# A change to a kernel

A Trainium2 kernel in raw Bass. Each change is traced through the code before it is run; then its result is given, and at the end why.

## The inputs

From the reference program:

~~~python
kernel_name = 'mk_macaron_d2_jaxref_r8_55f65a'
~~~

The reference program's inputs, by name, type and shape:

~~~text
L0_attn_x: float32 [8, 256, 128]
L0_attn_W_q: float32 [128, 1024]
L0_attn_W_k: float32 [128, 1024]
L0_attn_W_v: float32 [128, 1024]
L0_attn_W_o: float32 [1024, 128]
L0_ffn_Wr: float32 [128, 8]
L0_ffn_norm_w: float32 [8, 128]
L0_ffn_Wg: float32 [8, 128, 256]
L0_ffn_Wu: float32 [8, 128, 256]
L0_ffn_Wd: float32 [8, 256, 128]
L0_ffn_f_norm: float32 [128]
L0_ffn_fWg: float32 [128, 64]
L0_ffn_fWu: float32 [128, 64]
L0_ffn_fWd: float32 [64, 128]
L1_attn_W_q: float32 [128, 128]
L1_attn_W_k: float32 [128, 128]
L1_attn_W_v: float32 [128, 128]
L1_attn_W_o: float32 [128, 128]
L1_ffn_gate_w: float32 [128, 8]
L1_ffn_gate_b: float32 [8]
L1_ffn_sh_w1: float32 [128, 512]
L1_ffn_sh_b1: float32 [512]
L1_ffn_sh_w2: float32 [512, 128]
L1_ffn_sh_b2: float32 [128]
L1_ffn_ew1: float32 [8, 128, 512]
L1_ffn_eb1: float32 [8, 512]
L1_ffn_ew2: float32 [8, 512, 128]
L1_ffn_eb2: float32 [8, 128]
~~~

## The kernel

This version passes the check below. Parts that the changes do not touch are left out, as marked.

~~~python
from contextlib import ExitStack
import concourse.bass as bass
from concourse import mybir
F32 = mybir.dt.float32
F32R = mybir.dt.float32r
BF16 = mybir.dt.bfloat16
ALU = mybir.AluOpType
ACT = mybir.ActivationFunctionType
AX = mybir.AxisListType
P = 128
NB, T = 8, 256
NT = NB * T // P
TOK = NB * T
W512 = 512
NC = TOK // W512
NE = 8
SEQ = NE + 1
CAP = 512
NM = 4
MISC = 8
LN_EPS = 1e-5
RMS_EPS = 1e-6
def layer_norm(nc, g, sb, sem, mixture, split=True):
    x, xr, PS = g["x"], g["xr"], g["PS"]
# ... lines 25 to 37 left out
    def pool_part(pool):
        pool.memset(eps_ln[:], LN_EPS).then_inc(s_eps, 1)
        pool.memset(eps_rms[:], RMS_EPS).then_inc(s_eps, 1)
    def act_part(act):
# ... lines 42 to 48 left out
        for k in range(NC):
            cols = slice(k * W512, (k + 1) * W512)
            act.wait_ge(s_tr, k + 1)
            act.activation(g["xT"][:, cols], PS[:, k, :], ACT.Copy).then_inc(s_xT, 1)
            if split:
                act.activation(g["xhi"][:, cols], PS[:, k, :], ACT.Copy).then_inc(s_xT, 1)
    def dve_part(dve):
        n = [0]
        def then(ins):
            n[0] += 1
            ins.then_inc(s_ln, 1)
            dve.wait_ge(s_ln, n[0])
# ... lines 61 to 64 left out
        dve.tensor_tensor(m2[:], st[:, :, 2], st[:, :, 5], ALU.add)
        then(dve.tensor_tensor(diff[:], st[:, :, 1], st[:, :, 4], ALU.subtract))
        then(dve.tensor_tensor(diff[:], diff[:], diff[:], ALU.mult))
        then(dve.scalar_tensor_tensor(out=m2[:], in0=diff[:], scalar=P / 4.0, in1=m2[:],
# ... lines 69 to 81 left out
        def low(k):
            cols = slice(k * W512, (k + 1) * W512)
            dve.wait_ge(s_xT, 2 * (k + 1))
            dve.tensor_tensor(g["xlo"][:, cols], g["xT"][:, cols], g["xhi"][:, cols].bitcast(F32),
                              ALU.subtract).then_inc(s_xlo, 1)
        for t in range(NT):
            dve.tensor_scalar(xr[:, t, :], x[:, t, :], mean[:, t:t + 1], row_scale[:, t:t + 1],
                              ALU.subtract, ALU.mult).then_inc(s_xr, 1)
            if split and t % 4 == 3 and t > 8:
                low(t // 4 - 2)
# ... lines 92 to 94 left out
    def pe_part(pe):
        for t in range(NT):
            pe.wait_ge(s_xr, t + 1)
            ins = pe.transpose(PS[:, t // 4, (t % 4) * P:(t % 4 + 1) * P], xr[:, t, :], g["ident"][:])
            if t % 4 == 3:
                ins.then_inc(s_tr, 1)
    return pool_part, act_part, dve_part, pe_part, rms, s_xT, s_xlo
def mixture_block(nc, g, tag, kind, weights):
    x, xr, PS = g["x"], g["xr"], g["PS"]
    A = kind == "A"
    NF = 2 if A else 4
    NF0 = 1 if A else 4
    QF = 2 if A else 1
    UP = NM * P
    WC = UP + NF * P + MISC
    LAST = SEQ - 1
    with ExitStack() as c:
        def sb(name, shape, dt=F32):
            return c.enter_context(nc.sbuf_tensor(f"{tag}_{name}", shape, dt))
        def sem(name):
            return g["sem"](f"{tag}_{name}")
# ... lines 116 to 129 left out
        wrow = [sb(f"wrow{i}", [P, TOK]) for i in range(3)]
        gate = [sb(f"gate{i}", [P, NF, W512]) for i in range(2)] if A else None
        hid = [sb(f"hid{i}", [P, NF, W512]) for i in range(2)]
        hhi = [sb(f"hhi{i}", [P, NF, W512], F32R) for i in range(2)]
        hlo = [sb(f"hlo{i}", [P, NF, W512], F32R) for i in range(2)]
        part = [sb(f"part{i}", [P, W512]) for i in range(2)]
        acc = sb("acc", [P, TOK])
        kept = sb("kept", [P, TOK])
# ... lines 138 to 165 left out
        SPLIT = 6 if A else 5
        n_first, n_second = (1, 2) if A else (2, 1)
        block = c.enter_context(nc.Block())
        def banks(n):
            return QF * feats(n)
        def feats(n):
            return 0 if isinstance(n, int) and n == 0 else NC * NF0 + (n - 1) * (NC * NF)
        def low(engine, n, k):
            first = isinstance(n, int) and n == 0
            nf = NF0 if first else NF
            if not (first and k < 2):
                engine.wait_ge(s_down, 4 * n + k - 1)
            for m in range(nf):
                engine.wait_ge(s_hhi if A else s_gelu, feats(n) + nf * k + m + 1)
                engine.tensor_tensor(hlo[k % 2][:, m, :], hid[k % 2][:, m, :], hhi[k % 2][:, m, :].bitcast(F32),
                                     ALU.subtract).then_inc(s_lo, 1)
        @block.sync
        def _(sp):
            def load(n, i):
                sp.dma_start(raw[i][:], weights[bass.ds(n, 1)].rearrange("a p c -> (a p) c")).then_inc(s_raw[i], 16)
            load(0, 0)
            load(1, 1)
            with sp.Fori(2, LAST, 2) as n:
                sp.wait_ge(s_down, 4 * n - 4)
                load(n, 0)
                sp.wait_ge(s_down, 4 * n)
                load(n + 1, 1)
            sp.wait_ge(s_down, 4 * LAST - 4)
            load(LAST, 0)
        @block.gpsimd
        def _(pool):
            one = g["ones"][:, 0:1]
            def split(n, i, reused):
                at = n * SPLIT
                pool.wait_ge(s_raw[i], 8 * n + (16 if i == 0 else 8))
                if reused:
# ... lines 202 to 214 left out
                pool.tensor_tensor(dnhi[i][:], dn, one.to_broadcast([P, NF * P]), ALU.mult).then_inc(s_split, 1)
                pool.wait_ge(s_split, at + SPLIT - 2)
                pool.tensor_tensor(uplo[i][:], src, uphi[i][:].bitcast(F32), ALU.subtract).then_inc(s_split, 1)
                pool.tensor_tensor(dnlo[i][:], dn, dnhi[i][:].bitcast(F32), ALU.subtract).then_inc(s_split, 1)
                if A:
                    pool.wait_ge(s_split, at + SPLIT - 1)
            def weigh_acc(k, cols):
                pool.wait_ge(s_part, 4 + k + 1)
                pool.wait_ge(s_rowc, k + 1)
                pool.tensor_tensor(acc[:, cols], acc[:, cols], wrow[1][:, cols], ALU.mult).then_inc(s_comb, 1)
            def add_kept(k, cols):
                pool.wait_ge(s_part, 4 + k + 1)
                pool.wait_ge(s_rowc, (8 if A else 0) + k + 1)
                pool.tensor_tensor(kept[:, cols], kept[:, cols], wrow[2 if A else 1][:, cols],
                                   ALU.mult).then_inc(s_comb, 1)
                if A:
                    pool.wait_ge(s_comb, 4 + 2 * k + 1)
                    pool.wait_ge(s_acc, 4 + k)
                else:
                    pool.wait_ge(s_comb, 2 * k + 1)
                pool.tensor_tensor(acc[:, cols], acc[:, cols], kept[:, cols], ALU.add).then_inc(s_comb, 1)
            def add_bias(k, cols):
                pool.wait_ge(s_rowc, 8 + k + 1)
                pool.wait_ge(s_acc, 4 + k)
                pool.tensor_tensor(acc[:, cols], acc[:, cols], wrow[2][:, cols], ALU.add).then_inc(s_comb, 1)
            def add_rows(k, cols):
                tiles = slice(4 * k, 4 * k + 4)
                by = (g["fscale"][:, tiles].unsqueeze(2) if A else half[:].unsqueeze(2)).to_broadcast([P, 4, P])
                pool.tensor_tensor(xr[:, tiles, :], xr[:, tiles, :], by, ALU.mult).then_inc(s_skip, 1)
                pool.wait_ge(s_skip, 2 * k + 1)
                pool.tensor_tensor(x[:, tiles, :], x[:, tiles, :], xr[:, tiles, :], ALU.add).then_inc(s_skip, 1)
            first_extra, second_extra = (weigh_acc, add_kept) if A else (add_kept, add_bias)
            def add(n, extra=None, count=0):
                for k in range(NC):
                    cols = slice(k * W512, (k + 1) * W512)
                    if extra:
                        extra(k, cols)
                    pool.wait_ge(s_part, 4 * n + k + 1)
                    if count:
                        pool.wait_ge(s_comb, (0 if n == 2 else 4 * n_first) + count * (k + 1))
                    if not (isinstance(n, int) and n == 2 and k == 0):
                        pool.wait_ge(s_acc, 4 * n - 8 + k)
                    pool.tensor_tensor(acc[:, cols], acc[:, cols], part[k % 2][:], ALU.add).then_inc(s_acc, 1)
# ... lines 258 to 278 left out
        def _(pe):
            def group(k):
                return slice(k * W512, (k + 1) * W512)
            def up(n, i, k):
                nf = NF0 if isinstance(n, int) and n == 0 else NF
# ... lines 284 to 301 left out
            def down(n, i, k):
                first = isinstance(n, int) and n == 0
                nf = NF0 if first else NF
                pe.wait_ge(s_lo, feats(n) + nf * (k + 1))
                if not (first and k < 2):
                    pe.wait_ge(s_part, 4 * n + k - 1)
                for f in range(nf):
                    w, bank = slice(f * P, (f + 1) * P), PS[:, k % 2, :]
                    pe.matmul(bank, dnhi[i][:, w], hhi[k % 2][:, f, :], start=f == 0, stop=False)
                    pe.matmul(bank, dnlo[i][:, w], hhi[k % 2][:, f, :], start=False, stop=False)
                    ins = pe.matmul(bank, dnhi[i][:, w], hlo[k % 2][:, f, :], start=False, stop=f == nf - 1)
                ins.then_inc(s_down, 1)
            def rows(at, which, reuse):
                for k in range(NC):
                    if reuse or k >= 2:
                        pe.wait_ge(s_rowc, at + k - 1)
                    pe.matmul(PS[:, 2 + k % 2, :], which[:], g["wT"][:, group(k)], start=True, stop=True).then_inc(s_row, 1)
            def one_pass(n, i):
                up(n, i, 0)
                down(n - 1, 1 - i, NC - 1)
                rows(4 * n, pick[i], True)
                for k in range(1, NC):
                    up(n, i, k)
                    down(n, i, k - 1)
# ... lines 326 to 387 left out
        def _(act):
            def copy_rows(at, i, reuse=False):
                if reuse:
                    act.wait_ge(s_part, at - 4)
                    if i == 1:
                        act.wait_ge(s_comb, 4 * n_first)
                for k in range(NC):
                    act.wait_ge(s_row, at + k + 1)
                    act.activation(wrow[i][:, k * W512:(k + 1) * W512], PS[:, 2 + k % 2, :], ACT.Copy).then_inc(s_rowc, 1)
            def step(n, i, k):
                first = isinstance(n, int) and n == 0
# ... lines 399 to 415 left out
                if A:
                    if not (first and k < 2):
                        act.wait_ge(s_down, 4 * n + k - 1)
                    for m in range(nf):
                        act.wait_ge(s_gu, feats(n) + nf * k + m + 1)
                        act.activation(hhi[k % 2][:, m, :], hid[k % 2][:, m, :], ACT.Copy).then_inc(s_hhi, 1)
            def one_pass(n, i):
                step(n, i, 0)
                copy_rows(4 * n, i, True)
                for k in range(1, NC):
                    step(n, i, k)
            act_norm(act)
            act.wait_ge(s_lmax, 1)
            act.activation(ex[:], lg[:], ACT.Exp).then_inc(s_ex, 1)
            for k in range(NC):
                step(0, 0, k)
            for k in range(NC):
                step(1, 1, k)
            for k in range(NC):
                act.wait_ge(s_wtr, k + 1)
                act.activation(g["wT"][:, k * W512:(k + 1) * W512], PS[0:32, 2 + k % 2, :], ACT.Copy).then_inc(s_wT, 1)
            step(2, 0, 0)
            copy_rows(0, 1)
            step(2, 0, 1)
            copy_rows(4, 0)
            step(2, 0, 2)
            copy_rows(8, 2)
            step(2, 0, 3)
            with act.Fori(3, LAST - 1, 2) as n:
                one_pass(n, 1)
                one_pass(n + 1, 0)
            one_pass(LAST - 1, 1)
            one_pass(LAST, 0)
        @block.vector
        def _(dve):
            n_rt = [0]
            def then(ins):
                n_rt[0] += 1
                ins.then_inc(s_rt, 1)
                dve.wait_ge(s_rt, n_rt[0])
            def over(a):
                return a.unsqueeze(2).to_broadcast([P, NT, NE])
            def route_logits():
                dve.wait_ge(s_logit, 1)
                logits = PS[:, 2, 0:NT * NE].rearrange("p (t e) -> p t e", e=NE)
                if A:
                    then(dve.tensor_tensor(lg[:], logits, over(rms[:]), ALU.mult))
                else:
                    gb = g["gate_b"][:].unsqueeze(1).to_broadcast([P, NT, NE])
                    then(dve.tensor_tensor(lg[:], logits, gb, ALU.add))
                then(dve.tensor_reduce(mx[:], lg[:], AX.X, ALU.max))
                dve.tensor_tensor(lg[:], lg[:], over(mx[:]), ALU.subtract).then_inc(s_lmax, 1)
            def route_softmax():
                dve.wait_ge(s_ex, 1)
                then(dve.tensor_reduce(sm[:], ex[:], AX.X, ALU.add))
                then(dve.reciprocal(rs[:], sm[:]))
                then(dve.tensor_tensor(pr[:], ex[:], over(rs[:]), ALU.mult))
            def route_top(i):
                left = pr if i == 0 else rank
                order = g["order"][:].unsqueeze(1).to_broadcast([P, NT, NE])
                then(dve.tensor_reduce(mx[:], left[:], AX.X, ALU.max))
                then(dve.tensor_tensor(tot[:], left[:], over(mx[:]), ALU.is_equal))
                then(dve.tensor_tensor(tot[:], tot[:], order, ALU.mult))
                then(dve.tensor_reduce(mx[:], tot[:], AX.X, ALU.max))
                if i == 0:
                    then(dve.tensor_tensor(top[:], tot[:], over(mx[:]), ALU.is_equal))
                    then(dve.scalar_tensor_tensor(out=rank[:], in0=top[:], scalar=-2.0, in1=pr[:],
                                                  op0=ALU.mult, op1=ALU.add))
                else:
                    then(dve.tensor_tensor(tot[:], tot[:], over(mx[:]), ALU.is_equal))
                    dve.tensor_tensor(sel[:], top[:], tot[:], ALU.add).then_inc(s_sel, 1)
            def route_chosen():
                dve.wait_ge(s_sel, 1)
                then(dve.tensor_tensor(pr[:], pr[:], sel[:], ALU.mult))
                then(dve.tensor_reduce(sm[:], pr[:], AX.X, ALU.add))
            def route_places():
                if not A:
                    return
                dve.wait_ge(s_cum, 2)
                cum = PS[:, 3, 0:NT * NE].rearrange("p (t e) -> p t e", e=NE)
                then(dve.tensor_copy(tot[:], PS[:, 3, NT * NE:2 * NT * NE].rearrange("p (t e) -> p t e", e=NE)))
                then(dve.tensor_tensor(rank[:], cum, tot[:], ALU.subtract))
                a, b = tot, tmp
                step = 1
                while step < NT:
                    dve.tensor_copy(b[:, 0:step, :], a[:, 0:step, :])
                    then(dve.tensor_tensor(b[:, step:, :], a[:, step:, :], a[:, 0:NT - step, :], ALU.add))
                    a, b = b, a
                    step *= 2
                then(dve.tensor_tensor(rank[:], rank[:], a[:], ALU.add))
            def route_weights():
                dve.wait_ge(s_clear, 2)
                if A:
                    then(dve.scalar_tensor_tensor(out=rank[:], in0=rank[:], scalar=CAP - 0.5, in1=sel[:],
                                                  op0=ALU.is_gt, op1=ALU.mult))
                    then(dve.tensor_reduce(wfull[:, :, 0], rank[:], AX.X, ALU.max))
                    then(dve.tensor_scalar(rs[:], wfull[:, :, 0], -1.0, 1.0, ALU.mult, ALU.add))
                    dve.tensor_tensor(wfull[:, :, 1:SEQ], pr[:], over(rs[:]), ALU.mult)
                    then(dve.tensor_tensor(sm[:], sm[:], rs[:], ALU.mult))
                    then(dve.tensor_scalar(sm[:], sm[:], 0.5, 0.5, ALU.mult, ALU.add))
                    dve.tensor_tensor(g["fscale"][:], sm[:], rms[:], ALU.mult)
                else:
                    then(dve.tensor_scalar(sm[:], sm[:], 1e-9, None, ALU.add))
                    then(dve.reciprocal(rs[:], sm[:]))
                    dve.tensor_tensor(wfull[:, :, 1:SEQ], pr[:], over(rs[:]), ALU.mult)
                    then(dve.memset(wfull[:, :, 0:1], 1.0))
                then(dve.tensor_copy(whi[:], wfull[:]))
                dve.tensor_copy(wpack[:, :, 0:16], whi[:].bitcast(F32))
                dve.tensor_tensor(wpack[:, :, 16:32], wfull[:], whi[:].bitcast(F32), ALU.subtract).then_inc(s_wp, 1)
            def hidden(n, k):
                first = isinstance(n, int) and n == 0
                nf = NF0 if first else NF
                if A:
                    for m in range(nf):
                        at = feats(n) + nf * k + m
                        q = 2 * (nf * k + m) + 1
                        dve.wait_ge(s_gelu, at + 1)
                        dve.wait_ge(s_ring, banks(n) + q + 1)
                        dve.tensor_tensor(hid[k % 2][:, m, :], gate[k % 2][:, m, :], PS[:, 4 + q % 4, :],
                                          ALU.mult).then_inc(s_gu, 1)
            def weigh(n, i, k):
                cols = slice(k * W512, (k + 1) * W512)
                zero, one = (isinstance(n, int) and n == m for m in (0, 1))
                dve.wait_ge(s_down, 4 * n + k + 1)
                if zero or one:
                    dve.tensor_copy((kept if A == zero else acc)[:, cols], PS[:, k % 2, :]).then_inc(s_part, 1)
                    return
                two = isinstance(n, int) and n == 2
                dve.wait_ge(s_rowc, (4 if two else 4 * n) + k + 1)
                if not (two and k < 2):
                    dve.wait_ge(s_acc, 4 * n + k - 9)
                dve.tensor_tensor(part[k % 2][:], PS[:, k % 2, :], wrow[i][:, cols], ALU.mult).then_inc(s_part, 1)
            def one_pass(n, i):
                for k in range(NC):
                    hidden(n, k)
                    low(dve, n, k)
                    if k:
                        weigh(n, i, k - 1)
                    else:
                        weigh(n - 1, 1 - i, NC - 1)
            def early(n, k):
                hidden(n, k)
                if A and n == k == 1:
                    dve.wait_ge(s_lo, feats(1) + NF)
                if not A or (n and k):
                    low(dve, n, k)
                if k:
                    weigh(n, n, k - 1)
                elif n:
                    weigh(0, 0, NC - 1)
            dve_norm(dve)
            route_logits()
            early(0, 0)
            route_softmax()
            early(0, 1)
            route_top(0)
            early(0, 2)
            early(0, 3)
            route_top(1)
            early(1, 0)
            route_chosen()
            early(1, 1)
            route_places()
            early(1, 2)
            route_weights()
            early(1, 3)
            one_pass(2, 0)
            with dve.Fori(3, LAST - 1, 2) as n:
                one_pass(n, 1)
                one_pass(n + 1, 0)
            one_pass(LAST - 1, 1)
            one_pass(LAST, 0)
            weigh(LAST, 0, NC - 1)
            for k in range(NC):
                tiles = slice(4 * k, 4 * k + 4)
                dve.wait_ge(s_back, k + 1)
                got = PS[:, 4 + k, :].rearrange("p (t d) -> p t d", t=4)
                dve.scalar_tensor_tensor(out=x[:, tiles, :], in0=got, scalar=0.5, in1=x[:, tiles, :],
                                         op0=ALU.mult, op1=ALU.add).then_inc(s_fin, 1)
def hla_block(nc, g, tag, W):
    x, PS = g["x"], g["PS"]
    HP = 8
    UN = 2 * HP
    DK = 64
    BLK = 3 * P
    with ExitStack() as c:
        def sb(name, shape, dt=F32):
            return c.enter_context(nc.sbuf_tensor(f"{tag}_{name}", shape, dt))
        def sem(name):
            return g["sem"](f"{tag}_{name}")
        pool_norm, act_norm, dve_norm, pe_norm, _, s_xT, s_xlo = layer_norm(nc, g, sb, sem, None)
        w = {n: sb("w" + n, [P, HP * P]) for n in "qkv"}
        whi = {n: sb("whi" + n, [P, HP * P], F32R) for n in "qkv"}
        wlo = {n: sb("wlo" + n, [P, HP * P], F32R) for n in "qkv"}
        wo = sb("wo", [P, HP, P])
        xbhi, xblo = sb("xbhi", [P, W512], F32R), sb("xblo", [P, W512], F32R)
        V = sb("V", [P, 4, HP * P])
        qT = [sb(f"qT{i}", [P, W512]) for i in range(2)]
        kT = [sb(f"kT{i}", [P, W512]) for i in range(2)]
        Am = [sb(f"Am{i}", [P, 2, BLK]) for i in range(2)]
        Wm = [sb(f"Wm{i}", [P, 2, BLK]) for i in range(2)]
        OT = sb("OT", [P, HP, W512])
        s_w = {n: sem("s_w" + n) for n in "qkvo"}
        s_whi = sem("s_whi")
        s_wlo = sem("s_wlo")
        s_xb = sem("s_xb")
        s_proj = sem("s_proj")
        s_evac = sem("s_evac")
        s_A = sem("s_A")
        s_Am = sem("s_Am")
        s_W = sem("s_W")
        s_Wm = sem("s_Wm")
        s_O = sem("s_O")
        s_OT = sem("s_OT")
        s_res = sem("s_res")
        block = c.enter_context(nc.Block())
        @block.sync
        def _(sp):
            for n in "qkv":
                sp.dma_start(w[n][:], W[n]).then_inc(s_w[n], 16)
            sp.dma_start(wo[:], W["o"]).then_inc(s_w["o"], 16)
        @block.gpsimd
        def _(pool):
            pool_norm(pool)
            for i, n in enumerate("qkv"):
                pool.wait_ge(s_w[n], 16)
                pool.tensor_tensor(whi[n][:], w[n][:], g["ones"][:, 0:1].to_broadcast([P, HP * P]),
                                   ALU.mult).then_inc(s_whi, 1)
                pool.wait_ge(s_whi, i + 1)
                pool.tensor_tensor(wlo[n][:], w[n][:], whi[n][:].bitcast(F32), ALU.subtract).then_inc(s_wlo, 1)
        @block.scalar
        def _(act):
            act_norm(act)
            with act.Fori(0, NC) as it:
                def copy(dst, j, bank):
                    act.wait_ge(s_proj, 26 * it + j + 1)
                    act.activation(dst, PS[:, bank, :], ACT.Copy).then_inc(s_evac, 1)
                def copy_qk(h):
                    j = 0 if h == 0 else 8 + 2 * h
                    if h >= 2:
                        act.wait_ge(s_A, 32 * it + 4 * (h - 1))
                    copy(qT[h % 2][:], j, 0)
                    copy(kT[h % 2][:], j + 1, 1)
                def copy_o(h):
                    act.wait_ge(s_O, UN * it + 2 * h + 2)
                    act.activation(OT[:, h, :], PS[:, 6 + h % 2, :], ACT.Copy).then_inc(s_OT, 1)
                copy_qk(0)
                for j in range(8):
                    copy(V[:, j // 2, j % 2 * W512:(j % 2 + 1) * W512], 2 + j, j % 2)
                copy_qk(1)
                for h in range(HP):
                    if h + 2 < HP:
                        copy_qk(h + 2)
                    copy_o(h)
        @block.vector
        def _(dve):
            dve_norm(dve)
            dve.wait_ge(s_xlo, NC)
            with dve.Fori(0, NC) as it:
                dve.tensor_copy(xbhi[:], g["xhi"][:, bass.ds(it * W512, W512)]).then_inc(s_xb, 1)
                dve.tensor_copy(xblo[:], g["xlo"][:, bass.ds(it * W512, W512)]).then_inc(s_xb, 1)
                def mask(u, full, done, dst, bank, used):
                    for h in range(2):
                        n = 32 * it + 2 * u + h
                        dve.wait_ge(full, n + 1)
                        if used is not None:
                            dve.wait_ge(*used(h))
                        dve.tensor_tensor(dst[u % 2][:, h, :], PS[:, bank + h, 0:BLK], g["tri"][:],
                                          ALU.mult).then_inc(done, 1)
                def mask_a(u):
                    mask(u, s_A, s_Am, Am, 2, (lambda h: (s_W, 32 * it + 2 * u - 4 + h + 1)) if u >= 2 else None)
                def mask_w(u):
                    mask(u, s_W, s_Wm, Wm, 4, (lambda h: (s_O, UN * it + u - 1)) if u >= 2 else None)
                mask_a(0)
                for u in range(UN):
                    if u + 1 < UN:
                        mask_a(u + 1)
                    mask_w(u)
                for j in range(2):
                    dve.wait_ge(s_proj, 26 * it + 24 + j + 1)
                    rows = x[:, bass.ds(it * 4 + 2 * j, 2), :]
                    dve.tensor_tensor(rows, rows, PS[:, j, 0:2 * P].rearrange("p (t d) -> p t d", t=2),
                                      ALU.add).then_inc(s_res, 1)
        @block.tensor
        def _(pe):
            def proj(bank, lhs, rhs):
                (lh, ll), (rh, rl) = lhs, rhs
                pe.matmul(PS[:, bank, :], lh, rh, start=True, stop=False)
                pe.matmul(PS[:, bank, :], lh, rl, start=False, stop=False)
                pe.matmul(PS[:, bank, :], ll, rh, start=False, stop=True).then_inc(s_proj, 1)
            pe_norm(pe)
            pe.wait_ge(s_wlo, 3)
            pe.wait_ge(s_w["o"], 16)
            pe.wait_ge(s_xlo, NC)
            with pe.Fori(0, NC) as it:
                turn = bass.ds(it * W512, W512)
                def proj_qk(h):
                    j = 0 if h == 0 else 8 + 2 * h
                    for i, n in enumerate("qk"):
                        if j + i >= 2:
                            pe.wait_ge(s_evac, 24 * it + j + i - 1)
                        cols = slice(h * P, (h + 1) * P)
                        proj(i, (whi[n][:, cols], wlo[n][:, cols]), (g["xhi"][:, turn], g["xlo"][:, turn]))
                def proj_v(j):
                    rows, cols = slice(j // 2 * P, (j // 2 + 1) * P), slice(j % 2 * W512, (j % 2 + 1) * W512)
                    pe.wait_ge(s_evac, 24 * it + j + 1)
                    proj(j % 2, (xbhi[:, rows], xblo[:, rows]), (whi["v"][:, cols], wlo["v"][:, cols]))
                def scores(u):
                    h, b = divmod(u, 2)
                    pe.wait_ge(s_evac, 24 * it + (2 if h == 0 else 10 + 2 * h))
                    for i in range(2):
                        if u:
                            pe.wait_ge(s_Am, 32 * it + 2 * u - 2 + i + 1)
                        d, at = slice(i * DK, (i + 1) * DK), b * T
                        k, q = kT[h % 2][d, :], qT[h % 2][d, :]
                        pe.matmul(PS[:, 2 + i, 0:T], k[:, at:at + P], q[:, at:at + T], start=True, stop=True)
                        pe.matmul(PS[:, 2 + i, T:BLK], k[:, at + P:at + T], q[:, at + P:at + T],
                                  start=True, stop=True).then_inc(s_A, 1)
                def square(u):
                    for i in range(2):
                        pe.wait_ge(s_Am, 32 * it + 2 * u + i + 1)
                        if u:
                            pe.wait_ge(s_Wm, 32 * it + 2 * u - 2 + i + 1)
                        a = Am[u % 2][:, i, :]
                        pe.matmul(PS[:, 4 + i, 0:T], a[:, 0:P], a[:, 0:T], start=True, stop=True)
                        pe.matmul(PS[:, 4 + i, T:BLK], a[:, P:T], a[:, P:T], start=True, stop=False)
                        pe.matmul(PS[:, 4 + i, T:BLK], a[:, T:BLK], a[:, T:BLK],
                                  start=False, stop=True).then_inc(s_W, 1)
                def output(u):
                    h, b = divmod(u, 2)
                    if u == 0:
                        pe.wait_ge(s_evac, 24 * it + 10)
                    if b == 0 and h >= 2:
                        pe.wait_ge(s_OT, HP * it + h - 1)
                    pe.wait_ge(s_Wm, 32 * it + 2 * u + 2)
                    bank, at = PS[:, 6 + h % 2, :], b * T
                    for j in range(2):
                        for i in range(2):
                            d = slice(i * DK, (i + 1) * DK)
                            v = V[:, 2 * b + j, (2 * h + i) * DK:(2 * h + i + 1) * DK]
                            wm = Wm[u % 2][:, i, :]
                            src = wm[:, 0:T] if j == 0 else wm[:, T:BLK]
                            ins = pe.matmul(bank[d, at + j * P:at + T], v, src, start=(b == 0 and j == 0),
                                            stop=(b == 1 and j == 1), skip_group_check=True)
                    ins.then_inc(s_O, 1)
                pe.wait_ge(s_xb, 2 * it + 2)
                proj_qk(0)
                for j in range(8):
                    proj_v(j)
                scores(0)
                for u in range(UN):
                    if u % 2 == 0 and u // 2 + 1 < HP:
                        proj_qk(u // 2 + 1)
                    if u + 1 < UN:
                        scores(u + 1)
                    square(u)
                    if u:
                        output(u - 1)
                output(UN - 1)
                pe.wait_ge(s_OT, HP * it + HP)
                for j in range(2):
                    for t in range(2):
                        for h in range(HP):
                            rows = slice((2 * j + t) * P, (2 * j + t + 1) * P)
                            ins = pe.matmul(PS[:, j, t * P:(t + 1) * P], OT[:, h, rows], wo[:, h, :],
                                            start=(h == 0), stop=(h == HP - 1))
                    ins.then_inc(s_proj, 1)
def attention_block(nc, g, tag, W, cst):
    x, PS = g["x"], g["PS"]
    G, J = 4, 4
    H, DH = 16, 8
    SCALE = DH ** -0.5
    BLK = 3 * P
    with ExitStack() as c:
        def sb(name, shape, dt=F32):
            return c.enter_context(nc.sbuf_tensor(f"{tag}_{name}", shape, dt))
        def sem(name):
            return g["sem"](f"{tag}_{name}")
        pool_norm, act_norm, dve_norm, pe_norm, _, s_xT, _ = layer_norm(nc, g, sb, sem, None, split=False)
        w = sb("w", [P, 4, P])
        wrot = sb("wrot", [P, 2, P])
        cs = sb("cs", [P, 2 * T])
        spread = sb("spread", [P, 4, G, P])
        spreadr = sb("spreadr", [P, 4, G, P], F32R)
        unit = sb("unit", [P, H, P])
        unitr = sb("unitr", [P, H, P], F32R)
        maskf = sb("maskf", [P, 4 * P])
        maskb = sb("maskb", [P, 4 * P], BF16)
        identb = sb("identb", [P, P], BF16)
        xb = [sb(f"xb{i}", [P, T]) for i in range(2)]
        tq = sb("tq", [P, 2, 2 * T])
        qk = sb("qk", [P, 2, T])
        qkhi, qklo = sb("qkhi", [P, 2, T], F32R), sb("qklo", [P, 2, T], F32R)
        S = [sb(f"S{i}", [P, 2, G, T], F32R) for i in range(2)]
        V = [sb(f"V{i}", [P, 2, H, 32]) for i in range(2)]
        nmax = sb("nmax", [P, 2, H])
        nhi = sb("nhi", [P, 2, H], F32R)
        mp = sb("mp", [P, 2, 32])
        mT = [sb(f"mT{i}", [P, BLK], F32R) for i in range(2)]
        PT = sb("PT", [P, G, J, BLK])
        OT = sb("OT", [P, G, T])
        rden = sb("rden", [P, 2, H])
        at = sb("at", [P, 2, P])
        atT = sb("atT", [P, 2, P])
        s_w = sem("s_w")
        s_set = sem("s_set")
        s_setp = sem("s_setp")
        s_xb = sem("s_xb")
        s_proj = sem("s_proj")
        s_v = sem("s_v")
        s_rot = sem("s_rot")
        s_hi = sem("s_hi")
        s_spread = sem("s_spread")
        s_S = sem("s_S")
        s_s1 = sem("s_s1")
        s_mx = sem("s_mx")
        s_mp = sem("s_mp")
        s_mtr = sem("s_mtr")
        s_mT = sem("s_mT")
        s_s2 = sem("s_s2")
        s_p = sem("s_p")
        s_pv = sem("s_pv")
        s_ot = sem("s_ot")
        s_otr = sem("s_otr")
        s_at = sem("s_at")
        s_atr = sem("s_atr")
        s_atT = sem("s_atT")
        s_o = sem("s_o")
        s_res = sem("s_res")
        SETUP = 8
        block = c.enter_context(nc.Block())
        @block.sync
        def _(sp):
            for dst, src in ((w, W), (cs, cst["cs"]), (spread, cst["spread"]), (unit, cst["unit"]), (maskf, cst["mask"])):
                sp.dma_start(dst[:], src).then_inc(s_w, 16)
        @block.gpsimd
        def _(pool):
            pool_norm(pool)
            for i in range(2):
                pool.memset(V[i][:], 0.0).then_inc(s_setp, 1)
            for i in range(2):
                pool.memset(mT[i][:].bitcast(F32), 0.0).then_inc(s_setp, 1)
        @block.scalar
        def _(act):
            def high(m):
                act.wait_ge(s_rot, 3 * m + 2)
                act.activation(qkhi[:], qk[:], ACT.Copy).then_inc(s_hi, 1)
            def split_values(m, i):
                act.wait_ge(s_proj, 2 * m + 2)
                act.activation(V[i][:, :, :, 0:DH], PS[:, 6, 0:T].rearrange("p (t h d) -> p t h d", t=2, d=DH),
                               ACT.Copy).then_inc(s_v, 1)
            def spread_copies(m, i, bs):
                for b in bs:
                    act.wait_ge(s_spread, 4 * m + b + 1)
                    act.activation(S[i][:, b % 2, b // 2 * 2:b // 2 * 2 + 2, :],
                                   PS[:, 7 - b % 2, :].rearrange("p (g t) -> p g t", g=2), ACT.Copy).then_inc(s_S, 1)
            def maxima(m, i):
                act.wait_ge(s_mtr, m + 1)
                act.activation(mT[i][0:32, P:BLK], PS[0:32, 6, 0:T], ACT.Copy).then_inc(s_mT, 1)
                act.activation(mT[i][0:32, 0:P], PS[0:32, 6, P:T], ACT.Copy).then_inc(s_mT, 1)
            def exps(n, bs):
                for b in bs:
                    act.wait_ge(s_s2, 8 * n + b + 1)
                    if not (isinstance(n, int) and n == 0):
                        act.wait_ge(s_pv, 4 * n - 3 + b // 2)
                    gq, j = b // 2, b % 2 * 2
                    act.activation(PT[:, gq, j:j + 2, :], PS[:, j:j + 2, P:W512], ACT.Exp, scale=SCALE).then_inc(s_p, 1)
            def transposed(t):
                act.wait_ge(s_atr, t + 1)
                act.activation(atT[:], PS[:, 4, 0:T].rearrange("p (t q) -> p t q", t=2), ACT.Copy).then_inc(s_atT, 1)
            def turn(n, i, front=True, tail=True):
                exps(n, (0,))
                if front:
                    high(n + 1)
                exps(n, (1,))
                if front:
                    split_values(n + 1, 1 - i)
                exps(n, (2,))
                if tail:
                    transposed(n - 1)
                if front:
                    spread_copies(n + 1, 1 - i, (0, 1))
                exps(n, (3,))
                if front:
                    spread_copies(n + 1, 1 - i, (2, 3))
                exps(n, (4, 5, 6, 7))
                if front:
                    maxima(n + 1, 1 - i)
            act_norm(act)
            act.wait_ge(s_setp, 4)
            act.wait_ge(s_set, SETUP)
            high(0)
            split_values(0, 0)
            spread_copies(0, 0, range(4))
            maxima(0, 0)
            turn(0, 0, tail=False)
            with act.Fori(0, NB // 2 - 1) as pair_of_turns:
                n = 2 * pair_of_turns + 1
                turn(n, 1)
                turn(n + 1, 0)
            turn(NB - 1, 1, front=False)
            transposed(NB - 1)
        @block.vector
        def _(dve):
            def rows_in_place(m, i):
                dve.tensor_copy(xb[i][:], g["xT"][:, m * T:(m + 1) * T] if isinstance(m, int)
                                else g["xT"][:, bass.ds(m * T, T)]).then_inc(s_xb, 1)
            def rotate(m):
                dve.wait_ge(s_proj, 2 * m + 1)
                both = cs[:].unsqueeze(1).to_broadcast([P, 2, 2 * T])
                dve.tensor_tensor(tq[:], PS[:, 6:8, :], both, ALU.mult).then_inc(s_rot, 1)
                dve.wait_ge(s_rot, 3 * m + 1)
                dve.tensor_tensor(qk[:], tq[:, :, 0:T], tq[:, :, T:2 * T], ALU.add).then_inc(s_rot, 1)
            def rests(m):
                dve.wait_ge(s_hi, m + 1)
                dve.tensor_tensor(qklo[:], qk[:], qkhi[:].bitcast(F32), ALU.subtract).then_inc(s_rot, 1)
            def maxima(m, bs):
                for b in bs:
                    qt, a, j = b % 2, b // 8, b // 2 % 4
                    dve.wait_ge(s_s1, 16 * m + b + 1)
                    K = P * (qt + 1)
                    src = PS[:, 6 + b % 2, :].rearrange("p (g k) -> p g k", g=2)[:, :, 0:K]
                    dst = nmax[:, qt, :].rearrange("p (g j) -> p g j", j=J)[:, 2 * a:2 * a + 2, j]
                    dve.tensor_reduce(dst, src, AX.X, ALU.max, negate=True).then_inc(s_mx, 1)
            def pack(m):
                dve.wait_ge(s_mx, 16 * m + 16)
                dve.tensor_copy(nhi[:], nmax[:]).then_inc(s_mp, 1)
                dve.wait_ge(s_mp, 3 * m + 1)
                dve.tensor_copy(mp[:, :, 0:H], nhi[:].bitcast(F32)).then_inc(s_mp, 1)
                dve.tensor_tensor(mp[:, :, H:2 * H], nmax[:], nhi[:].bitcast(F32), ALU.subtract).then_inc(s_mp, 1)
            def weighted_values(n, b):
                dve.wait_ge(s_pv, 4 * n + 2 * b + 2)
                dve.tensor_copy(OT[:, 2 * b:2 * b + 2, :],
                                PS[:, 4 + b, :].rearrange("p (g t) -> p g t", g=2)).then_inc(s_ot, 1)
            def normalised(t):
                for qt in range(2):
                    dve.wait_ge(s_otr, 2 * t + qt + 1)
                    got = PS[:, 4 + qt, :].rearrange("p (h d) -> p h d", d=32)
                    dve.reciprocal(rden[:, qt, :], got[:, :, DH]).then_inc(s_at, 1)
                    dve.wait_ge(s_at, 4 * t + 2 * qt + 1)
                    dve.tensor_tensor(at[:, qt, :].rearrange("p (h d) -> p h d", d=DH), got[:, :, 0:DH],
                                      rden[:, qt, :].unsqueeze(2).to_broadcast([P, H, DH]),
                                      ALU.mult).then_inc(s_at, 1)
            def residual(t):
                dve.wait_ge(s_o, t + 1)
                rows = x[:, bass.ds(2 * t, 2), :]
                dve.tensor_tensor(rows, rows, PS[:, 5, 0:T].rearrange("p (t d) -> p t d", t=2),
                                  ALU.add).then_inc(s_res, 1)
# ... lines 964 to 1009 left out
        def _(pe):
            def project(m):
                cols = bass.ds(m * T, T)
                for p in (1, 0):
                    if p == 0 and not (isinstance(m, int) and m == 0):
                        pe.wait_ge(s_mT, 2 * m)
                    pe.matmul(PS[:, 6 + p, 0:T], w[:, p, :], g["xT"][:, cols], start=True, stop=True)
                    ins = pe.matmul(PS[:, 6 + p, T:2 * T], wrot[:, p, :], g["xT"][:, cols], start=True, stop=True)
                ins.then_inc(s_proj, 1)
            def project_v(m, i):
                pe.wait_ge(s_xb, m + 1)
                pe.wait_ge(s_rot, 3 * m + 1)
                for t in range(2):
                    ins = pe.matmul(PS[:, 6, t * P:(t + 1) * P], xb[i][:, t * P:(t + 1) * P], w[:, 2, :],
                                    start=True, stop=True)
                ins.then_inc(s_proj, 1)
            def spread_out(m, bs):
                pe.wait_ge(s_rot, 3 * m + 3)
                for b in bs:
# ... lines 1029 to 1032 left out
                    for e in range(2):
                        p, gr = b % 2, b // 2 * 2 + e
                        dst = PS[:, 7 - b % 2, e * T:(e + 1) * T]
                        pe.matmul(dst, spreadr[:, 2 * p, gr, :], qkhi[:, p, :], start=True, stop=False)
                        ins = pe.matmul(dst, spreadr[:, 2 * p + 1, gr, :], qklo[:, p, :], start=False, stop=True)
                    ins.then_inc(s_spread, 1)
            def scores_down(m, i, bs):
# ... lines 1040 to 1054 left out
            def maxima(m):
                pe.wait_ge(s_mp, 3 * m + 3)
                for t in range(2):
                    ins = pe.transpose(PS[0:32, 6, t * P:(t + 1) * P], mp[:, t, :], g["ident"][:])
                ins.then_inc(s_mtr, 1)
            def scores(n, i, b):
                gr = b // 2
                if b == 0:
                    pe.wait_ge(s_mT, 2 * n + 2)
                if not (isinstance(n, int) and n == 0 and b < 2):
                    pe.wait_ge(s_p, 8 * n + b - 1)
                for e in range(2):
                    j = b % 2 * 2 + e
                    pe.matmul(PS[:, j, P:W512], unitr[:, 4 * gr + j, :], mT[i][:], start=True, stop=False,
                              skip_group_check=True)
                    pe.matmul(PS[:, j, P:3 * P], identb[:], maskb[:, 2 * P:4 * P], start=False, stop=False,
                              skip_group_check=True)
                for e in range(2):
                    j = b % 2 * 2 + e
                    r = slice(32 * j, 32 * j + 32)
                    pe.matmul(PS[:, j, 0:T], S[i][r, 1, gr, P:T], S[i][r, 0, gr, :],
                              start=False, stop=True, skip_group_check=True)
                    ins = pe.matmul(PS[:, j, T:2 * T], S[i][r, 1, gr, 0:P], S[i][r, 0, gr, :],
                                    start=False, stop=True, skip_group_check=True)
                ins.then_inc(s_s2, 1)
            def values(n, i, gr):
                pe.wait_ge(s_p, 8 * n + 2 * gr + 2)
                if gr % 2 == 0 and not (isinstance(n, int) and n == 0):
                    pe.wait_ge(s_res if gr else s_atT, n)
                for k in range(2):
                    for j in range(J):
                        dst = PS[32 * j:32 * j + 32, 4 + gr // 2, gr % 2 * T + k * P:(gr % 2 + 1) * T]
                        src = PT[:, gr, j, P:BLK] if k == 0 else PT[:, gr, j, 0:P]
                        ins = pe.matmul(dst, V[i][:, k, 4 * gr + j, :], src, start=(gr % 2 == 0 and k == 0),
                                        stop=(k == 1), skip_group_check=True)
                ins.then_inc(s_pv, 1)
            def token_major(t):
                pe.wait_ge(s_ot, 2 * t + 2)
                for qt in range(2):
                    for gr in range(G):
                        ins = pe.transpose(PS[:, 4 + qt, gr * P:(gr + 1) * P], OT[:, gr, qt * P:(qt + 1) * P],
                                           g["ident"][:])
                    ins.then_inc(s_otr, 1)
            def transposed(t):
                pe.wait_ge(s_at, 4 * t + 4)
                for qt in range(2):
                    ins = pe.transpose(PS[:, 4, qt * P:(qt + 1) * P], at[:, qt, :], g["ident"][:])
                ins.then_inc(s_atr, 1)
            def output(t):
                pe.wait_ge(s_atT, t + 1)
                for qt in range(2):
                    ins = pe.matmul(PS[:, 5, qt * P:(qt + 1) * P], atT[:, qt, :], w[:, 3, :], start=True, stop=True)
                ins.then_inc(s_o, 1)
# ... lines 1108 to 1154 left out
def macaron(nc, a, out, stages=6):
    with ExitStack() as ctx:
        def sb(name, shape, dt=F32):
            return ctx.enter_context(nc.sbuf_tensor(name, shape, dt))
        g = {
# ... lines 1160 to 1162 left out
            "PS": ctx.enter_context(nc.psum_tensor("PS", [P, 8, W512], F32)),
# ... lines 1164 to 1168 left out
        s_in = ctx.enter_context(nc.semaphore("s_in"))
        s_out = ctx.enter_context(nc.semaphore("s_out"))
        tokens = "(t p) d -> p t d"
        held = []
        def sem(name):
            held.append(nc.alloc_semaphore(name))
            return held[-1]
        g["sem"] = sem
        with nc.Block() as block:
            @block.sync
            def _(sp):
                sp.dma_start(g["x"][:], a["x"].rearrange(tokens, p=P)).then_inc(s_in, 16)
                for name in small:
                    sp.dma_start(g[name][:], a[name]).then_inc(s_in, 16)
                sp.wait_ge(s_in, 16 * (len(small) + 1))
        def mixture(kind, tag):
            mixture_block(nc, g, tag, kind, a["mix" + kind])
        def hla():
            hla_block(nc, g, "h", {n: a["hla_w" + n] for n in "qkvo"})
        def attention():
            attention_block(nc, g, "a", a["att_w"], {"cs": a["cs"], "spread": a["spread"], "unit": a["unit"], "mask": a["mask"]})
# ... lines 1190 to 1201 left out
            def _(sp):
                sp.dma_start(out.rearrange(tokens, p=P), g["x"][:]).then_inc(s_out, 16)
                sp.wait_ge(s_out, 16)
def _constants():
# ... lines 1206 to 1208 left out
    H, DH = 16, 8
# ... lines 1210 to 1212 left out
    later = np.where(i[:, None] < i[None, :], off, f(0))
    laterT = later.T.copy()
    j = np.arange(NE)
    c = {
        "ident": np.eye(P, dtype=f), "strict": (i[:, None] < i[None, :]).astype(f), "ones": one,
        "tri": np.concatenate([le, one, le], 1),
        "order": np.tile((NE - j).astype(f)[None], (P, 1)),
# ... lines 1220 to 1225 left out
    spread = np.zeros((P, 4, 4, P), f)
    for part, terms in enumerate(((0, 1), (2, 3), (0, 2), (1, 3))):
        for gr in range(4):
            for jj in range(4):
# ... lines 1230 to 1239 left out
def _layout(inputs):
# ... lines 1241 to 1250 left out
    FA = v["L0_ffn_Wg"].shape[2]
# ... lines 1252 to 1282 left out
def kernel(**inputs):
# ... lines 1284 to 1289 left out
    args = {k[3:]: nc.dram_tensor(k, z.shape, _mybir.dt.from_np(z.dtype), kind="ExternalInput").ap()
            for k, z in arrays.items()}
    out = nc.dram_tensor("out", (TOK, P), _mybir.dt.float32, kind="ExternalOutput").ap()
# ... lines 1293 to 1296 left out
~~~

## The check

Each version is built for the chip and then run in the instruction-level simulator with its race detector on. The run must end, and the outputs must be finite and agree with the reference within bounds. A version can fail by a data race, a semaphore race, a deadlock, NaN or inf, wrong values, a read of memory that it has not written, or a refusal by the build. The simulator fills memory that was never written with NaN and refuses most reads of bytes that still belong to an earlier tile. The race detector takes semaphore waits and drains, with what follows from them, as order. Queue order serves between TensorE's matmuls and transposes, except in the row-tile case below; on another engine it does not order a compute instruction's write after an earlier compute instruction's read, whatever the distance. It also counts as data races, when nothing orders them, two engines on one PSUM bank and 32-partition quadrant, reads included; two matmuls from different row tiles of one tiling mode into one bank and quadrant; and two Pool instructions in which different Q7 cores both read or both write the same 16 partitions, the cores being counted from each operand's start partition. A wait on an engine's compute instruction covers its earlier compute instructions. Most reads of SBUF or PSUM bytes last written under another tensor's name are refused, padding included.

## Change 1, to the kernel above

~~~diff
--- before.py
+++ after.py
@@ -612,7 +612,11 @@
         V = sb("V", [P, 4, HP * P])
         qT = [sb(f"qT{i}", [P, W512]) for i in range(2)]
         kT = [sb(f"kT{i}", [P, W512]) for i in range(2)]
+        qkhi = [sb(f"qkhi{i}", [P, 2, W512], F32R) for i in range(2)]
+        qklo = [sb(f"qklo{i}", [P, 2, W512], F32R) for i in range(2)]
         Am = [sb(f"Am{i}", [P, 2, BLK]) for i in range(2)]
+        Ahi = [sb(f"Ahi{i}", [P, 2, T], F32R) for i in range(2)]
+        Alo = [sb(f"Alo{i}", [P, 2, T], F32R) for i in range(2)]
         Wm = [sb(f"Wm{i}", [P, 2, BLK]) for i in range(2)]
         OT = sb("OT", [P, HP, W512])
         s_w = {n: sem("s_w" + n) for n in "qkvo"}
@@ -621,6 +625,10 @@
         s_xb = sem("s_xb")
         s_proj = sem("s_proj")
         s_evac = sem("s_evac")
+        s_qkhi = sem("s_qkhi")
+        s_qklo = sem("s_qklo")
+        s_Ahi = sem("s_Ahi")
+        s_Alo = sem("s_Alo")
         s_A = sem("s_A")
         s_Am = sem("s_Am")
         s_W = sem("s_W")
@@ -655,7 +663,14 @@
                     if h >= 2:
                         act.wait_ge(s_A, 32 * it + 4 * (h - 1))
                     copy(qT[h % 2][:], j, 0)
+                    act.activation(qkhi[h % 2][:, 0, :], PS[:, 0, :], ACT.Copy).then_inc(s_qkhi, 1)
                     copy(kT[h % 2][:], j + 1, 1)
+                    act.activation(qkhi[h % 2][:, 1, :], PS[:, 1, :], ACT.Copy).then_inc(s_qkhi, 1)
+                def high_a(u):
+                    act.wait_ge(s_Am, 32 * it + 2 * u + 2)
+                    if u >= 2:
+                        act.wait_ge(s_W, 32 * it + 2 * u - 2)
+                    act.activation(Ahi[u % 2][:], Am[u % 2][:, :, 0:T], ACT.Copy).then_inc(s_Ahi, 1)
                 def copy_o(h):
                     act.wait_ge(s_O, UN * it + 2 * h + 2)
                     act.activation(OT[:, h, :], PS[:, 6 + h % 2, :], ACT.Copy).then_inc(s_OT, 1)
@@ -664,6 +679,8 @@
                     copy(V[:, j // 2, j % 2 * W512:(j % 2 + 1) * W512], 2 + j, j % 2)
                 copy_qk(1)
                 for h in range(HP):
+                    high_a(2 * h)
+                    high_a(2 * h + 1)
                     if h + 2 < HP:
                         copy_qk(h + 2)
                     copy_o(h)
@@ -686,10 +703,29 @@
                     mask(u, s_A, s_Am, Am, 2, (lambda h: (s_W, 32 * it + 2 * u - 4 + h + 1)) if u >= 2 else None)
                 def mask_w(u):
                     mask(u, s_W, s_Wm, Wm, 4, (lambda h: (s_O, UN * it + u - 1)) if u >= 2 else None)
+                def low_qk(h):
+                    for i, full in ((0, qT), (1, kT)):
+                        dve.wait_ge(s_qkhi, 2 * HP * it + 2 * h + i + 1)
+                        if h >= 2:
+                            dve.wait_ge(s_A, 32 * it + 4 * (h - 1))
+                        dve.tensor_tensor(qklo[h % 2][:, i, :], full[h % 2][:], qkhi[h % 2][:, i, :].bitcast(F32),
+                                          ALU.subtract).then_inc(s_qklo, 1)
+                def low_a(u):
+                    dve.wait_ge(s_Ahi, UN * it + u + 1)
+                    if u >= 2:
+                        dve.wait_ge(s_W, 32 * it + 2 * u - 2)
+                    dve.tensor_tensor(Alo[u % 2][:], Am[u % 2][:, :, 0:T], Ahi[u % 2][:].bitcast(F32),
+                                      ALU.subtract).then_inc(s_Alo, 1)
+                low_qk(0)
                 mask_a(0)
+                low_a(0)
+                low_qk(1)
                 for u in range(UN):
                     if u + 1 < UN:
                         mask_a(u + 1)
+                        if u % 2 == 0 and 2 <= u // 2 + 1 < HP:
+                            low_qk(u // 2 + 1)
+                        low_a(u + 1)
                     mask_w(u)
                 for j in range(2):
                     dve.wait_ge(s_proj, 26 * it + 24 + j + 1)
@@ -722,22 +758,27 @@
                     proj(j % 2, (xbhi[:, rows], xblo[:, rows]), (whi["v"][:, cols], wlo["v"][:, cols]))
                 def scores(u):
                     h, b = divmod(u, 2)
-                    pe.wait_ge(s_evac, 24 * it + (2 if h == 0 else 10 + 2 * h))
+                    pe.wait_ge(s_qklo, 2 * HP * it + 2 * h + 2)
                     for i in range(2):
                         if u:
                             pe.wait_ge(s_Am, 32 * it + 2 * u - 2 + i + 1)
                         d, at = slice(i * DK, (i + 1) * DK), b * T
                         k, q = kT[h % 2][d, :], qT[h % 2][d, :]
-                        pe.matmul(PS[:, 2 + i, 0:T], k[:, at:at + P], q[:, at:at + T], start=True, stop=True)
+                        hi, lo = qkhi[h % 2][d, :, :], qklo[h % 2][d, :, :]
+                        for n, (kk, qq) in enumerate(((hi, hi), (hi, lo), (lo, hi))):
+                            pe.matmul(PS[:, 2 + i, 0:T], kk[:, 1, at:at + P], qq[:, 0, at:at + T],
+                                      start=n == 0, stop=n == 2)
                         pe.matmul(PS[:, 2 + i, T:BLK], k[:, at + P:at + T], q[:, at + P:at + T],
                                   start=True, stop=True).then_inc(s_A, 1)
                 def square(u):
+                    pe.wait_ge(s_Alo, UN * it + u + 1)
                     for i in range(2):
-                        pe.wait_ge(s_Am, 32 * it + 2 * u + i + 1)
                         if u:
                             pe.wait_ge(s_Wm, 32 * it + 2 * u - 2 + i + 1)
                         a = Am[u % 2][:, i, :]
-                        pe.matmul(PS[:, 4 + i, 0:T], a[:, 0:P], a[:, 0:T], start=True, stop=True)
+                        hi, lo = Ahi[u % 2][:, i, :], Alo[u % 2][:, i, :]
+                        for n, (aa, bb) in enumerate(((hi, hi), (hi, lo), (lo, hi))):
+                            pe.matmul(PS[:, 4 + i, 0:T], aa[:, 0:P], bb, start=n == 0, stop=n == 2)
                         pe.matmul(PS[:, 4 + i, T:BLK], a[:, P:T], a[:, P:T], start=True, stop=False)
                         pe.matmul(PS[:, 4 + i, T:BLK], a[:, T:BLK], a[:, T:BLK],
                                   start=False, stop=True).then_inc(s_W, 1)
~~~

### Trace

1. Hunks, in order.
   - Hunk 1: new SBUF tensors `qkhi`, `qklo` (two each of [P, 2, 512] F32R) and `Ahi`, `Alo` (two each of [P, 2, 256] F32R).
   - Hunk 2: new semaphores `s_qkhi`, `s_qklo`, `s_Ahi`, `s_Alo`.
   - Hunk 3: ACT `copy_qk` gains a second read of PSUM bank 0 and of bank 1, into `qkhi`; new `high_a(u)` reads `Am`, writes `Ahi`.
   - Hunk 4: ACT calls `high_a(2h)` and `high_a(2h+1)` at the head of each `h` trip.
   - Hunk 5: DVE `low_qk(h)` writes `qklo`, `low_a(u)` writes `Alo`; calls are placed among the masks.
   - Hunk 6: PE `scores` waits on `s_qklo` in place of `s_evac` and makes three products into banks 2 and 3; `square` waits on `s_Alo` in place of `s_Am` and makes three products into banks 4 and 5.

2. Space. `qkhi` is 2·2·512·4 = 8192 bytes per partition, `qklo` the same, `Ahi` and `Alo` 4096 each: 24 KiB. The block's printed large tensors come to 12+12+12 (w, whi, wlo) + 4 (wo) + 4 (xb) + 16 (V) + 8 (qT, kT) + 6 + 6 (Am, Wm) + 16 (OT) = 96 KiB, so 120 KiB after. The global `g` tensors are partly left out, so no full total can be formed; the large ones visible by use (x, xr, xT, xhi, xlo and wT at about 8 KiB each) leave room under the roughly 208 KiB usable.

3. Operands. The ACT copies go from PSUM or SBUF to F32R in SBUF, as `xhi` is made. The DVE subtractions read SBUF with `.bitcast(F32)`. The new matmuls pair F32R with F32R. Partitions `d` start at 0 or 64 for lhs and rhs alike, and the two row halves write different banks (2 and 3). No illegal operand appears.

4. PSUM accumulation in `scores`. For bank 2+i, columns 0:256 take start at n == 0, then two accumulating products; only afterwards does columns 256:384 use `start=True`. The first group is complete by then, so clearing its bits costs nothing. `square` has the same shape. Values here hold.

5. `copy_qk` is next, with `it` = 0, h = 0. ACT runs:
   - `copy(qT[0], 0, 0)`: waits s_proj 1, reads bank 0, and its completion puts s_evac at 1.
   - `act.activation(qkhi[h % 2][:, 0, :], PS[:, 0, :], ACT.Copy).then_inc(s_qkhi, 1)`: reads bank 0 again and raises only s_qkhi.
   - `copy(kT[0], 1, 1)`: waits s_proj 2, s_evac becomes 2; then the `qkhi` read of bank 1.

   Who may overwrite bank 0 after s_evac is 1? PE runs `proj_qk(0)`, then `proj_v(0)`, which does `pe.wait_ge(s_evac, 24 * it + j + 1)` = 1 and then `proj(0, ...)`, writing `PS[:, 0, :]`.

6. Question: does anything order that write after the second read of bank 0? The only wait before `proj_v(0)` is s_evac >= 1, met by the first copy. A wait on an engine's compute instruction covers its compute instructions before the incrementing one, and the `qkhi` read comes after it. PE's earlier waits (s_xr in `pe_norm`, s_wlo, s_w["o"], s_xlo, s_xb) have nothing to do with this read. `s_qkhi` is waited on only by DVE in `low_qk`, and PE's first dependence on that is `scores(0)`, after all eight `proj_v`. So ACT reading bank 0 and PE writing bank 0, all four quadrants, are unordered. The Trainium skill's PSUM page says a TensorE write and a ScalarE read of one bank and quadrant collide and must be guarded by a semaphore. In time they overlap too: both become ready on the completion of the same `qT` copy.

7. Bank 1 is alike in part: `proj_v(1)` waits s_evac 2, reached at the `kT` copy, while the `qkhi[...][:, 1, :]` read follows it. For h = 1, `proj_qk(2)` has j = 12 and waits s_evac 11 before bank 0, 12 before bank 1. The 11 is reached by the `qT[1]` copy; 12 by the `kT[1]` copy. By then, however, PE has issued `scores(2)` (at u = 1), which waited s_qklo 4, and so covers both `qkhi` reads of head 1. That later instance closes; the first-head instance does not.

8. Reuse of the slots. `qkhi[h % 2]` and `qklo[h % 2]` for h >= 2 wait s_A 4(h-1), which covers scores 0 to 2h-3, with all of PE's readers of head h-2, and through their s_qklo wait DVE's read in `low_qk(h-2)`. `Ahi[u % 2]` and `Alo[u % 2]` wait s_W 2u-2, which is `square(u-2)` done. DVE's read of `Ahi[0]` in `low_a(0)` precedes `square(0)` through s_Alo 1, so `high_a(2)` rewriting it is ordered as well. Across trips of `it`, the first `copy_qk` waits for s_proj from a PE instruction after all of the earlier scores.

9. Mask reuse. `mask_a(u)` overwrites `Am[u % 2]` after s_W for u-2; ACT's `high_a(u-2)` read comes before that square through Ahi and Alo. Ordered.

10. The wait order of `high_a` against `copy_o`. ACT's sequence in the loop: high_a(0), high_a(1), copy_qk(2), copy_o(0), high_a(2), high_a(3), and so on. `copy_o(0)` waits `s_O` >= 2, meaning `output(0)` and `output(1)`.
    PE's sequence: scores(0); u=0: proj_qk(1), scores(1), square(0); u=1: scores(2), square(1), output(0); u=2: proj_qk(2), scores(3), square(2), output(1).
    `square(2)` waits s_Alo 3, which is `low_a(2)`; that waits s_Ahi 3, which is `high_a(2)`; and ACT issues that only after `copy_o(0)` has passed its wait for `output(1)`.

11. The cycle of step 10 is therefore copy_o(0) → output(1) → square(2) → low_a(2) → high_a(2) → copy_o(0). Before the change, `square(2)` waited on s_Am alone, which DVE supplied without ACT's `copy_o`. No schedule escapes it; it is a genuine hang, on the first trip of `it`, at u = 2.

12. The earlier part does run up to there: `low_a(0)` needs high_a(0), which follows copy_qk(1), whose projection at u = 0 waits only on s_evac 9 and 10. `mask_a(1)`, `low_a(1)`, `mask_w(0)` and `mask_a(2)` are all met. So the race of step 6 is executed well before the hang.

13. Weighing. There are two faults in `hla_block`, both independent of schedule. The unordered bank 0 access is met at `proj_v(0)`, almost at the start of the first trip; the cycle through `copy_o(0)` stops the run only at u = 2. A race detector that judges accesses as they run should report the PSUM bank first. If races were judged only after a completed run, the hang would be seen instead. The forecast is a data race, with deadlock as the alternative.

Verdict before the run: it fails with a data race (chance of passing: 2 in 100).

### Result

The version failed with a data race.

~~~text
PsumBankConflict: PSUM bank conflict (core 0): PE WRITE(PS) and the earlier Activation READ(PS) both use PSUM bank 0, partitions 0-31, and nothing orders them: the earlier instruction is Activation instruction #200 and engine PE is only synchronized with Activation instructions through #199.
Prior Instruction I-2448 : ACT Activation out=[dt.float32r@h_qkhi0_set:[[1024, 128], [1, 512]]] in=[dt.float32@PS_set:[[4096, 128], [1, 512]], 0, 1, 0] func=ActivationFunctionType.Copy  update:S[h_s_qkhi]++1
Current Instruction I-3219 :  PE Matmult wait:S[h_s_evac]>=R[PE_tmp_3216] out=[dt.float32@PS_set:[[4096, 128], [1, 512]]] in=[dt.float32r@h_whiv_set:[[1024, 128], [1, 512]], dt.float32r@h_xbhi_set:[[512, 128], [1, 128]]] start_tensor_calc=True stop_tensor_calc=False tile_size=(128, 128) tile_position=(0, 0) 
~~~

## Trying a fix

Step 6 found it: Activation #200 is the bank 0 read into `qkhi0`, PE is synchronized through #199, the `qT[0]` copy, and I-3219 is `proj_v(0)`. Step 7 gives bank 1, step 11 the hang behind both; each is mended.

~~~diff
--- before.py
+++ after.py
@@ -679,9 +679,12 @@
                     copy(V[:, j // 2, j % 2 * W512:(j % 2 + 1) * W512], 2 + j, j % 2)
                 copy_qk(1)
+                high_a(0)
+                high_a(1)
                 for h in range(HP):
-                    high_a(2 * h)
-                    high_a(2 * h + 1)
                     if h + 2 < HP:
                         copy_qk(h + 2)
+                    if h + 1 < HP:
+                        high_a(2 * h + 2)
+                        high_a(2 * h + 3)
                     copy_o(h)
         @block.vector
@@ -756,4 +759,6 @@
                     rows, cols = slice(j // 2 * P, (j // 2 + 1) * P), slice(j % 2 * W512, (j % 2 + 1) * W512)
                     pe.wait_ge(s_evac, 24 * it + j + 1)
+                    if j < 2:
+                        pe.wait_ge(s_qkhi, 2 * HP * it + j + 1)
                     proj(j % 2, (xbhi[:, rows], xblo[:, rows]), (whi["v"][:, cols], wlo["v"][:, cols]))
                 def scores(u):
~~~

`s_qkhi` rises by 16 a trip, so the new waits cover the two head 0 reads. `copy_o(h)` now follows `high_a(2h+2)`, which `square(2h+2)` needs before `output(2h+1)`. `copy_qk(h+2)` needs PE only through `output(2h)`, whose inputs come from earlier ACT work, so no cycle remains. `scores` waits already protect later heads. The remaining risk is an ordering fault in the new loops that the early stop hid; tensors and increments are unchanged. Chance of passing: 90 in 100.

The patched version passed the check.

The run confirms both hunks together, not either alone; no chip was run. The patch cures both faults: PE waits for both bank reads, and `high_a(2h+2)` no longer queues behind `copy_o(h)`. `copy_o(h)` also follows `high_a(2h+3)`, which breaking that cycle did not require. The forecast's "needs PE only through `output(2h)`" is false: `copy_qk(h+2)` also waits for `proj_qk(h+2)`, which PE issues next.

## Why change 1 failed

The deciding rule is the check's and the PSUM page's: a TensorE write and a ScalarE read of one bank and quadrant must be ordered. Before the change, each `s_evac` increment came from the bank's sole evacuating read, so it was enough.

On the chip the same overlap could occur: PE may start while ACT still streams 512 columns, and the page reports `PSUM_COLLISION`, status 1004 and mostly wrong read data for it.

The trace in hindsight. The verdict before the run was right. Step 6 decided it, by following `s_evac` 1 to `proj_v(0)` and showing that the second read lies behind it. One word proves false: step 11 says that `square(2)` waited on `s_Am` alone before the change, but it also waited on `s_Wm`, then as now. Before the change DVE raised that `s_Wm` in `mask_w(1)` without needing ACT's `copy_o`, so the step's conclusion stands.

The result settles step 13's doubt: the bank conflict is reported before any hang. The hang of steps 10 and 11 was not seen in a run, but the code bears it out, and the patched version removes that cycle along with the race. Step 7's bank 1 race at `proj_v(1)` follows from the code too, unreported; the patched version waits for `s_qkhi` 2 there.

Step 2's judgement that there is room rests partly on left-out tensors; the patched version has the same tensors, and it built and ran.

To carry over. When a second read of a PSUM bank is added beside an existing evacuation copy, check that the bank's next writer is ordered after the last of those reads, for example by a wait on that read's own increment, on that of a later compute instruction of the same engine, or on that of an instruction issued behind a wait for the read, as `scores(2)` does for head 1. When work is added to an in-order queue, check that no wait ahead of it depends on its result.
